# Layer-0 attention loop: two alternating PSUM accumulators for the aggregation product, and a later slot for the layer-0 result store and residual load on the sync queue

A Trainium2 kernel in raw Bass, reviewed for correctness before it was run.

## The reference

~~~python
import numpy as np
import jax
import jax.numpy as jnp
def _softmax(x, axis=-1):
    return jax.nn.softmax(x, axis=axis)
def _gelu(x):
    return jax.nn.gelu(x, approximate=True)
def _silu(x):
    return jax.nn.silu(x)
def _sigmoid(x):
    return jax.nn.sigmoid(x)
def _layernorm(x, axis=-1, eps=1e-05):
    m = jnp.mean(x, axis=axis, keepdims=True)
    v = jnp.var(x, axis=axis, keepdims=True)
    return (x - m) / jnp.sqrt(v + eps)
def _scatter_add(tgt, idx, src, axis=0):
    return tgt.at[idx].add(src)
def _segment_sum(src, seg, n):
    return jax.ops.segment_sum(src, seg, n)
kernel_name = 'mk_adj_preln_d2_adj_r2_1492f6'
def setup_inputs(seed: int=0):
    np.random.seed(seed)
    _w = jnp.asarray
    def _rec_inputs():
        import jax
        import jax.numpy as jnp
        _gk = jax.random.key(seed)
        x = -0.0005207 + 1.001 * jax.random.normal(jax.random.fold_in(_gk, 1), (8192, 128), jnp.float32)
        _a = jax.random.bernoulli(jax.random.fold_in(_gk, 2), 0.000244141, (8192, 8192))
        _a = jnp.logical_or(_a, jnp.swapaxes(_a, -1, -2))
        _a = jnp.logical_or(_a, jnp.eye(8192, dtype=bool))
        _af = _a.astype(jnp.float32)
        adj = _af
        return (x, adj)
    x, adj = _rec_inputs()
    def _L0_gnn_setup():
        import jax, jax.numpy as jnp
        import numpy as np
        NEG_INF = -9000000000000000.0
        ALPHA = 0.2
        key = jax.random.key(seed)
        ks = jax.random.split(key, 8)
        N, F = (4096, 128)
        h = jax.random.normal(ks[0], (N, F), dtype=jnp.float32)
        adj = jax.random.randint(ks[1], (N, N), 0, 2).astype(jnp.float32)
        W = jax.random.normal(ks[2], (F, F), dtype=jnp.float32) * 0.05
        a = jax.random.normal(ks[3], (2 * F, 1), dtype=jnp.float32) * 0.05
        w_ih = jax.random.normal(ks[4], (3 * F, F), dtype=jnp.float32) * 0.05
        w_hh = jax.random.normal(ks[5], (3 * F, F), dtype=jnp.float32) * 0.05
        b_ih = jax.random.normal(ks[6], (3 * F,), dtype=jnp.float32) * 0.05
        b_hh = jax.random.normal(ks[7], (3 * F,), dtype=jnp.float32) * 0.05
        return {'h': h, 'adj': adj, 'W': W, 'a': a, 'w_ih': w_ih, 'w_hh': w_hh, 'b_ih': b_ih, 'b_hh': b_hh}
    _L0_gnn_all = _L0_gnn_setup()
    _L0_gnn_in = {k: v for k, v in _L0_gnn_all.items() if k in ('W', 'a', 'w_ih', 'w_hh', 'b_ih', 'b_hh')}
    del _L0_gnn_all
    def _L1_gnn_setup():
        import jax, jax.numpy as jnp
        import numpy as np
        N_NODES = 8192
        D_FEAT = 128
        key = jax.random.key(seed)
        k1, k2, k3 = jax.random.split(key, 3)
        x = jax.random.normal(k1, (N_NODES, D_FEAT), dtype=jnp.float32)
        adj_matrix = jax.random.uniform(k2, (N_NODES, N_NODES), dtype=jnp.float32) / N_NODES
        W = jax.random.normal(k3, (D_FEAT, D_FEAT), dtype=jnp.float32) / np.sqrt(D_FEAT)
        b = jnp.zeros((D_FEAT,), dtype=jnp.float32)
        return {'x': x, 'adj_matrix': adj_matrix, 'W': W, 'b': b}
    _L1_gnn_all = _L1_gnn_setup()
    _L1_gnn_in = {k: v for k, v in _L1_gnn_all.items() if k in ('W', 'b')}
    del _L1_gnn_all
    return {'x': x, 'adj': adj, 'L0_gnn_W': _L0_gnn_in['W'], 'L0_gnn_a': _L0_gnn_in['a'], 'L0_gnn_w_ih': _L0_gnn_in['w_ih'], 'L0_gnn_w_hh': _L0_gnn_in['w_hh'], 'L0_gnn_b_ih': _L0_gnn_in['b_ih'], 'L0_gnn_b_hh': _L0_gnn_in['b_hh'], 'L1_gnn_W': _L1_gnn_in['W'], 'L1_gnn_b': _L1_gnn_in['b']}
def reference(x, adj, L0_gnn_W, L0_gnn_a, L0_gnn_w_ih, L0_gnn_w_hh, L0_gnn_b_ih, L0_gnn_b_hh, L1_gnn_W, L1_gnn_b):
    import jax
    import jax.numpy as jnp
    def _L0_gnn_ref(h, adj, W, a, w_ih, w_hh, b_ih, b_hh):
        import jax, jax.numpy as jnp
        import numpy as np
        NEG_INF = -9000000000000000.0
        ALPHA = 0.2
        F_out = W.shape[1]
        Wh = h @ W
        src = Wh @ a[:F_out]
        dst = Wh @ a[F_out:]
        e = jax.nn.leaky_relu(src + dst.T, ALPHA)
        att = jnp.where(adj > 0, e, NEG_INF)
        att = jax.nn.softmax(att, axis=1)
        h_prime = att @ Wh
        gi = h_prime @ w_ih.T + b_ih
        gh = h @ w_hh.T + b_hh
        i_r, i_z, i_n = jnp.split(gi, 3, axis=1)
        h_r, h_z, h_n = jnp.split(gh, 3, axis=1)
        r = jax.nn.sigmoid(i_r + h_r)
        z = jax.nn.sigmoid(i_z + h_z)
        n = jnp.tanh(i_n + r * h_n)
        return (1.0 - z) * n + z * h
    def _L1_gnn_ref(x, adj_matrix, W, b):
        import jax, jax.numpy as jnp
        import numpy as np
        N_NODES = 8192
        D_FEAT = 128
        h = jnp.einsum('nd,ed->ne', x, W) + b
        return jnp.matmul(adj_matrix, h)
    h = jnp.maximum(_layernorm(x, axis=-1), 0.0)
    x = x + _L0_gnn_ref(h, adj, L0_gnn_W, L0_gnn_a, L0_gnn_w_ih, L0_gnn_w_hh, L0_gnn_b_ih, L0_gnn_b_hh)
    h = jnp.maximum(_layernorm(x, axis=-1), 0.0)
    x = x + _L1_gnn_ref(h, adj, L1_gnn_W, L1_gnn_b)
    return x
_drawn_inputs = setup_inputs
def setup_inputs(seed=0):
    import zlib
    import numpy as np
    out = dict(_drawn_inputs(seed))
    spreads = {'L1_gnn_b': (0.0, 0.1)}
    factors = {'L0_gnn_a': 8.0, 'L0_gnn_b_hh': 4.693}
    for name, (base, spread) in spreads.items():
        noise = np.random.default_rng([zlib.crc32(name.encode()), seed]).standard_normal(out[name].shape)
        drawn = base * np.exp(spread * noise) if base else spread * noise
        out[name] = jnp.asarray(drawn.astype(out[name].dtype))
    for name, factor in factors.items():
        out[name] = (out[name] * factor).astype(out[name].dtype)
    return out
~~~

## The kernel before

This version passed the check below.

~~~python
from contextlib import ExitStack
import concourse.bass as bass
from concourse import mybir
N = 8192
F = 128
P = 128
NT = N // P
CH = 2048
NC = N // CH
GC = 512
NG = N // GC
GPC = CH // GC
NB = 4
LAG = 2
CREDIT = 1
SLOPE = 0.2
NEG = 9000000000000000.0
LEAST = -3.0e38
EPS = 1e-5
f32 = mybir.dt.float32
ALU = mybir.AluOpType
ACT = mybir.ActivationFunctionType
AX = mybir.AxisListType
def general_path(nc, x, adj, w, a, w_ih, w_hh, b_ih, b_hh, w1, b1, out):
    x_t = x.rearrange("(t p) f -> t p f", p=P)
    out_t = out.rearrange("(t p) f -> t p f", p=P)
    adj_t = adj.rearrange("(t p) n -> t p n", p=P)
    ctx = ExitStack()
    with ctx:
        def sb(name, shape, dt=f32):
            return ctx.enter_context(nc.sbuf_tensor("g_" + name, shape, dt))
        def ps(name):
            return ctx.enter_context(nc.psum_tensor("g_" + name, [P, 512], f32))
        def sem(name):
            return ctx.enter_context(nc.semaphore("g_" + name))
        H = sb("H", [P, NT, F])
        WH = sb("WH", [P, NT, F + 2])
        DB = sb("DB", [P, N])
        A = [sb(f"A{b}", [P, CH]) for b in range(2)]
        Z = [sb(f"Z{b}", [P, N]) for b in range(2)]
        PT = [sb(f"PT{b}", [P, GC]) for b in range(NB)]
        ident = sb("ident", [P, P])
        ones = sb("ones", [1, P])
        wext = sb("wext", [P, F + 2])
        wab = sb("wab", [P, P])
        wT = sb("wT", [P, F])
        w1T = sb("w1T", [P, F])
        acol = sb("acol", [P, 2])
        wihT = sb("wihT", [P, 3 * F])
        whhT = sb("whhT", [P, 3 * F])
        raw = Z[0][:, 0:7 * F].rearrange("p (c f) -> p c f", f=F)
        brow = Z[1][0:1, 0:7 * F]
        bsum = Z[1][0:1, 7 * F:9 * F]
        bias = sb("bias", [P, 4 * F])
        b1b = sb("b1b", [P, F])
        epst = sb("epst", [P, 1])
        stat = sb("stat", [P, 6])
        mv = sb("mv", [P, 2])
        std = sb("std", [P, 1])
        rstd = sb("rstd", [P, 1])
        hs = sb("hs", [P, F])
        xt = sb("xt", [P, F])
        hp = sb("hp", [P, F])
        gT = sb("gT", [P, 2 * F])
        gs = sb("gs", [P, 4 * F])
        rz = sb("rz", [P, 2 * F])
        nn = sb("nn", [P, F])
        tmp = sb("tmp", [P, F])
        x1s = sb("x1s", [P, F])
        ve = sb("ve", [P, 1])
        half = sb("half", [P, 1])
        scol = sb("scol", [P, 1])
        mx4 = sb("mx4", [P, NC])
        mx = sb("mx", [P, 1])
        mxs = sb("mxs", [P, 1])
        nm = sb("nm", [P, 1])
        rs = [sb(f"rs{b}", [P, NC]) for b in range(2)]
        rsum = sb("rsum", [P, 1])
        rden = sb("rden", [P, 1])
        x1_dram = nc.dram_tensor("x_after_layer_0", [N, F], f32)
        x1_t = x1_dram.ap().rearrange("(t p) f -> t p f", p=P)
        TP = [ps(f"TP{b}") for b in range(NB)]
        TG = ps("TG")
        GP = ps("GP")
        OP = ps("OP")
        s_in, s_id, s_tr, s_cp, s_v = (sem(n) for n in ("w_in", "w_id", "w_tr", "w_cp", "w_v"))
        with nc.Block() as block:
            @block.sync
            def _(sp):
                sp.dma_start(H[:, :, :], x.rearrange("(t p) f -> p t f", p=P)).then_inc(s_in, 16)
                sp.dma_start(raw[:, 0, :], w).then_inc(s_in, 16)
                sp.dma_start(raw[:, 1:4, :], w_ih.rearrange("(c p) f -> p c f", p=P)).then_inc(s_in, 16)
                sp.dma_start(raw[:, 4:7, :], w_hh.rearrange("(c p) f -> p c f", p=P)).then_inc(s_in, 16)
                sp.dma_start(w1T[:, :], w1).then_inc(s_in, 16)
                for c in range(2):
                    sp.dma_start(acol[:, c:c + 1], a[c * F:(c + 1) * F, :]).then_inc(s_in, 16)
                sp.dma_start(brow[0:1, 0:3 * F], b_ih.rearrange("(o n) -> o n", o=1)).then_inc(s_in, 16)
                sp.dma_start(brow[0:1, 3 * F:6 * F], b_hh.rearrange("(o n) -> o n", o=1)).then_inc(s_in, 16)
                sp.dma_start(brow[0:1, 6 * F:7 * F], b1.rearrange("(o n) -> o n", o=1)).then_inc(s_in, 16)
            @block.gpsimd
            def _(pool):
                nc.gpsimd.memset(ident[:, :], 0.0).then_inc(s_id, 1)
                nc.gpsimd.memset(ones[:, :], 1.0).then_inc(s_id, 1)
                nc.gpsimd.memset(epst[:, :], EPS).then_inc(s_id, 1)
                nc.gpsimd.memset(half[:, :], -0.5).then_inc(s_id, 1)
                pool.wait_ge(s_id, 4)
                nc.gpsimd.affine_select(out=ident[:, :], in_=ident[:, :], compare_op=ALU.not_equal, fill=1.0,
                                        base=0, pattern=[[-1, P]], channel_multiplier=1).then_inc(s_id, 1)
            @block.tensor
            def _(pe):
                pe.wait_ge(s_in, 160)
                pe.wait_ge(s_id, 5)
                for k in range(8):
                    src = raw[:, k, :] if k < 7 else w1T[:, :]
                    bank = (TP[0], TP[1])[k // 4]
                    ins = nc.tensor.transpose(bank[:, (k % 4) * F:(k % 4 + 1) * F], src, ident[:, :])
                ins.then_inc(s_tr, 1)
                pe.wait_ge(s_cp, 4)
                nc.tensor.matmul(TG[:, 0:2], wT[:, :], acol[:, :], start=True, stop=True).then_inc(s_tr, 1)
                pe.wait_ge(s_v, 1)
                nc.tensor.matmul(GP[:, 0:2 * F], ones[:, :], bsum[0:1, :], start=True, stop=True)
                nc.tensor.matmul(GP[:, 2 * F:3 * F], ones[:, :], brow[0:1, 2 * F:3 * F], start=True, stop=True)
                nc.tensor.matmul(GP[:, 3 * F:4 * F], ones[:, :], brow[0:1, 5 * F:6 * F], start=True, stop=True)
                nc.tensor.matmul(OP[:, 0:F], ones[:, :], brow[0:1, 6 * F:7 * F], start=True,
                                 stop=True).then_inc(s_tr, 1)
            @block.vector
            def _(dve):
                dve.wait_ge(s_in, 160)
                nc.vector.tensor_tensor(bsum[0:1, :], brow[0:1, 0:2 * F], brow[0:1, 3 * F:5 * F], ALU.add).then_inc(s_v, 1)
                dve.wait_ge(s_tr, 1)
                nc.vector.tensor_copy(wT[:, :], TP[0][:, 0:F]).then_inc(s_cp, 1)
                nc.vector.tensor_copy(wihT[:, :], TP[0][:, F:4 * F]).then_inc(s_cp, 1)
                nc.vector.tensor_copy(whhT[:, :], TP[1][:, 0:3 * F]).then_inc(s_cp, 1)
                nc.vector.tensor_copy(w1T[:, :], TP[1][:, 3 * F:4 * F]).then_inc(s_cp, 1)
                nc.vector.tensor_copy(wext[:, 0:F], raw[:, 0, :]).then_inc(s_v, 1)
                dve.wait_ge(s_tr, 2)
                nc.vector.tensor_copy(wext[:, F:F + 2], TG[:, 0:2]).then_inc(s_v, 1)
                nc.vector.tensor_copy(wab[:, :], TG[:, 1:2].to_broadcast([P, P])).then_inc(s_v, 1)
                dve.wait_ge(s_tr, 3)
                nc.vector.tensor_copy(bias[:, :], GP[:, :]).then_inc(s_v, 1)
                nc.vector.tensor_copy(b1b[:, :], OP[:, 0:F]).then_inc(s_v, 1)
        n_dve, n_std, n_hs, n_tr, n_hT, n_mm, n_wh = (
            sem(n) for n in ("n_dve", "n_std", "n_hs", "n_tr", "n_hT", "n_mm", "n_wh"))
        with nc.Block() as block:
            @block.vector
            def _(dve):
                dve.sem_inc(n_wh, CREDIT)
                with dve.Fori(0, NT) as t:
                    nc.vector.bn_stats(stat[:, :], H[:, t, :]).then_inc(n_dve, 1)
                    dve.drain()
                    nc.vector.bn_aggr(mv[:, :], stat[:, :]).then_inc(n_dve, 1)
                    dve.wait_ge(n_std, t + 1)
                    nc.vector.reciprocal(rstd[:, :], std[:, :]).then_inc(n_dve, 1)
                    dve.wait_ge(n_dve, t * 4 + 3)
                    dve.wait_ge(n_tr, CREDIT + t)
                    nc.vector.tensor_scalar(hs[:, :], H[:, t, :], mv[:, 0:1], rstd[:, :], ALU.subtract,
                                            ALU.mult).then_inc(n_dve, 1)
                    dve.wait_ge(n_dve, t * 4 + 4)
                    nc.vector.tensor_scalar(hs[:, :], hs[:, :], 0.0, None, ALU.max).then_inc(n_hs, 1)
                    dve.wait_ge(n_hs, t + 1)
                    nc.vector.tensor_scalar(H[:, t, :], hs[:, :], 1.0, None, ALU.mult)
                    dve.wait_ge(n_mm, CREDIT + t + 1)
                    nc.vector.tensor_scalar(WH[:, t, :], GP[:, 0:F + 2], 1.0, None, ALU.mult)
                    nc.vector.tensor_copy(DB[:, bass.ts(t, P)], GP[:, 2 * F:3 * F]).then_inc(n_wh, 1)
            @block.scalar
            def _(act):
                act.sem_inc(n_hT, CREDIT)
                with act.Fori(0, NT) as t:
                    act.wait_ge(n_dve, t * 4 + 2)
                    nc.scalar.activation(std[:, :], mv[:, 1:2], ACT.Sqrt, bias=epst[:, :]).then_inc(n_std, 1)
                    act.wait_ge(n_tr, CREDIT + t + 1)
                    act.wait_ge(n_mm, CREDIT + t)
                    nc.scalar.activation(gT[:, 0:F], TG[:, 0:F], ACT.Copy).then_inc(n_hT, 1)
            @block.tensor
            def _(pe):
                pe.sem_inc(n_tr, CREDIT)
                pe.sem_inc(n_mm, CREDIT)
                with pe.Fori(0, NT) as t:
                    pe.wait_ge(n_hs, t + 1)
                    pe.wait_ge(n_hT, CREDIT + t)
                    nc.tensor.transpose(TG[:, 0:F], hs[:, :], ident[:, :]).then_inc(n_tr, 1)
                    pe.wait_ge(n_hT, CREDIT + t + 1)
                    pe.wait_ge(n_wh, CREDIT + t)
                    nc.tensor.matmul(GP[:, 0:F + 2], gT[:, 0:F], wext[:, :], start=True, stop=True)
                    nc.tensor.matmul(GP[:, 2 * F:3 * F], wab[:, :], gT[:, 0:F], start=True,
                                     stop=True).then_inc(n_mm, 1)
        a_in = [sem(f"a_in{b}") for b in range(2)]
        a_v = [sem(f"a_v{b}") for b in range(2)]
        a_max = sem("a_max")
        a_ms = sem("a_ms")
        a_x = sem("a_x")
        a_l = sem("a_l")
        a_p = sem("a_p")
        a_tr = sem("a_tr")
        a_pt = sem("a_pt")
        a_mm = sem("a_mm")
        g_v, g_a, g_p, g_r = sem("g_v"), sem("g_a"), sem("g_p"), sem("g_r")
        x_in, x_out = sem("x_in"), sem("x_out")
        KM, KV, KA, KP = 3, 18, 4, 4
        def wait(eng, s, value):
            if not isinstance(value, int) or value > 0:
                eng.wait_ge(s, value)
        def slots(eng, slot, first, last):
            for T in range(first, 3):
                slot(T, T % 2)
            with eng.Fori(0, (NT - 4) // 2) as k:
                for d in range(3, 5):
                    slot(k * 2 + d, d % 2)
            for T in range(NT - 1, last + 1):
                slot(T, T % 2)
        with nc.Block() as block:
            @block.sync
            def _(sp):
                def slot(T, u, static=True):
                    if not (isinstance(T, int) and T >= NT):
                        for c in range(NC):
                            wait(sp, a_v[c % 2], T * 2 + c // 2)
                            sp.dma_start(A[c % 2][:, :], adj_t[T, :, c * CH:(c + 1) * CH]).then_inc(a_in[c % 2], 16)
                    if isinstance(T, int) and T < 2:
                        if T == 0:
                            sp.dma_start(xt[:, :], x_t[0, :, :]).then_inc(x_in, 16)
                        return
                    sp.wait_ge(g_v, (T - 2) * KV + 12)
                    sp.dma_start(x1_t[T - 2, :, :], x1s[:, :]).then_inc(x_out, 16)
                    if not (isinstance(T, int) and T > NT):
                        sp.dma_start(xt[:, :], x_t[T - 1, :, :]).then_inc(x_in, 16)
                slots(sp, slot, 0, NT + 1)
                sp.wait_ge(x_out, NT * 16)
            @block.vector
            def _(dve):
                def mask(e, u, c):
                    b = c % 2
                    if c == 0:
                        wait(dve, a_tr, (e - 1) * NG)
                        nc.vector.tensor_scalar(scol[:, :], WH[:, e, F:F + 1], 1.0, None, ALU.mult)
                    dve.wait_ge(a_in[b], (e * 2 + c // 2 + 1) * 16)
                    nc.vector.tensor_scalar(A[b][:, :], A[b][:, :], 0.0, -NEG, ALU.is_le, ALU.mult)
                    dve.drain()
                    nc.vector.tensor_tensor_reduce(out=Z[u][:, c * CH:(c + 1) * CH], in0=A[b][:, :],
                                                   in1=DB[:, c * CH:(c + 1) * CH], scale=1.0, scalar=LEAST,
                                                   op0=ALU.add, op1=ALU.max,
                                                   accum_out=mx4[:, c:c + 1]).then_inc(a_v[b], 1)
                def maximum(e, u):
                    wait(dve, a_v[1], (e + 1) * 2)
                    nc.vector.tensor_reduce(mx[:, :], mx4[:, :], AX.X, ALU.max).then_inc(a_max, 1)
                def shift(e):
                    dve.wait_ge(a_ms, e + 1)
                    nc.vector.scalar_tensor_tensor(nm[:, :], mxs[:, :], SLOPE, mxs[:, :], ALU.mult,
                                                   ALU.max).then_inc(a_max, 1)
                    dve.wait_ge(a_max, e * KM + 2)
                    nc.vector.tensor_scalar(nm[:, :], nm[:, :], -1.0, None, ALU.mult).then_inc(a_max, 1)
                def leaky(e, u, c):
                    dve.wait_ge(a_x, e * NC + c + 1)
                    z = Z[u][:, c * CH:(c + 1) * CH]
                    nc.vector.scalar_tensor_tensor(z, z, SLOPE, z, ALU.mult, ALU.max).then_inc(a_l, 1)
                def gru(g, part):
                    def after(n):
                        dve.wait_ge(g_v, g * KV + n)
                    def done(ins):
                        ins.then_inc(g_v, 1)
                    if part == 0:
                        dve.wait_ge(a_p, (g + 1) * NC)
                        done(nc.vector.tensor_reduce(rsum[:, :], rs[g_par[0]][:, :], AX.X, ALU.add))
                        after(1)
                        done(nc.vector.reciprocal(rden[:, :], rsum[:, :]))
                        nc.vector.tensor_scalar(hs[:, :], H[:, g, :], 1.0, None, ALU.mult)
                        after(2)
                        dve.wait_ge(a_mm, (g + 1) * NG)
                        done(nc.vector.tensor_scalar(hp[:, :], OP[:, 0:F], rden[:, :], None, ALU.mult))
                    elif part == 1:
                        dve.wait_ge(g_p, g * KP + 2)
                        done(nc.vector.tensor_tensor(gs[:, :], GP[:, :], bias[:, :], ALU.add))
                    elif part == 2:
                        dve.wait_ge(g_a, g * KA + 2)
                        done(nc.vector.tensor_scalar(rz[:, :], rz[:, :], 0.5, 0.5, ALU.mult, ALU.add))
                        after(5)
                        done(nc.vector.tensor_tensor(tmp[:, :], rz[:, 0:F], gs[:, 3 * F:4 * F], ALU.mult))
                        after(6)
                        done(nc.vector.tensor_tensor(tmp[:, :], tmp[:, :], gs[:, 2 * F:3 * F], ALU.add))
                    elif part == 3:
                        dve.wait_ge(g_a, g * KA + 3)
                        done(nc.vector.tensor_tensor(tmp[:, :], hs[:, :], nn[:, :], ALU.subtract))
                        after(8)
                        done(nc.vector.tensor_tensor(tmp[:, :], tmp[:, :], rz[:, F:2 * F], ALU.mult))
                        after(9)
                        done(nc.vector.tensor_tensor(tmp[:, :], tmp[:, :], nn[:, :], ALU.add))
                        after(10)
                        done(nc.vector.tensor_scalar(tmp[:, :], tmp[:, :], 1.0, None, ALU.mult))
                        after(11)
                        dve.wait_ge(x_in, (g + 1) * 16)
                        wait(dve, x_out, g * 16)
                        done(nc.vector.tensor_tensor(x1s[:, :], tmp[:, :], xt[:, :], ALU.add))
                        after(12)
                        done(nc.vector.bn_stats(stat[:, :], x1s[:, :]))
                        dve.drain()
                        done(nc.vector.bn_aggr(mv[:, :], stat[:, :]))
                        after(14)
                        done(nc.vector.tensor_scalar(ve[:, :], mv[:, 1:2], EPS, None, ALU.add))
                    elif part == 4:
                        dve.wait_ge(g_r, g + 1)
                        done(nc.vector.tensor_scalar(hp[:, :], x1s[:, :], mv[:, 0:1], rstd[:, :], ALU.subtract,
                                                     ALU.mult))
                        after(16)
                        done(nc.vector.tensor_scalar(hp[:, :], hp[:, :], 0.0, None, ALU.max))
                    else:
                        dve.wait_ge(g_p, g * KP + 4)
                        done(nc.vector.tensor_tensor(H[:, g, :], GP[:, 0:F], b1b[:, :], ALU.add))
                g_par = [0]
                ORDER = ["v0", "late", "g0", "v1", "v2", "g1", "v3", "max", "g2", "shift", "l0", "l1", "l2", "l3",
                         "g3", "g4"]
                def slot(T, u):
                    has_g = not (isinstance(T, int) and (T < 1 or T > NT))
                    has_e = not (isinstance(T, int) and T > NT - 2)
                    g_par[0] = 1 - u
                    for what in ORDER:
                        if what == "late":
                            if not (isinstance(T, int) and T < 2):
                                gru(T - 2, 5)
                        elif what[0] == "g":
                            if has_g:
                                gru(T - 1, int(what[1]))
                        elif has_e:
                            if what[0] == "v":
                                mask(T + 1, 1 - u, int(what[1]))
                            elif what[0] == "l":
                                leaky(T + 1, 1 - u, int(what[1]))
                            elif what == "max":
                                maximum(T + 1, 1 - u)
                            else:
                                shift(T + 1)
                for T in range(-1, 0):
                    slot(T, 1)
                slots(dve, slot, 0, NT + 1)
            @block.gpsimd
            def _(pool):
                def step(g):
                    pool.wait_ge(g_v, g * KV + 15)
                    nc.gpsimd.tensor_tensor(rstd[:, :], ve[:, :], half[:, :], ALU.pow).then_inc(g_r, 1)
                with pool.Fori(0, NT) as g:
                    step(g)
            @block.scalar
            def _(act):
                def add(e, u, c):
                    act.wait_ge(a_v[c % 2], e * 2 + c // 2 + 1)
                    z = Z[u][:, c * CH:(c + 1) * CH]
                    nc.scalar.activation(z, z, ACT.Identity, bias=scol[:, :]).then_inc(a_x, 1)
                def add_max(e):
                    act.wait_ge(a_max, e * KM + 1)
                    nc.scalar.activation(mxs[:, :], mx[:, :], ACT.Identity, bias=scol[:, :]).then_inc(a_ms, 1)
                def exp(e, u, c):
                    act.wait_ge(a_l, e * NC + c + 1)
                    if c == 0:
                        act.wait_ge(a_max, (e + 1) * KM)
                    z = Z[u][:, c * CH:(c + 1) * CH]
                    nc.scalar.activation(z, z, ACT.Exp, bias=nm[:, :], accum_out=rs[u][:, c:c + 1]).then_inc(a_p, 1)
                def copy(T, c):
                    act.wait_ge(a_tr, T * NG + c + 1)
                    wait(act, a_mm, T * NG + c + 1 - NB)
                    nc.scalar.activation(PT[c % NB][:, :], TP[c % NB][:, :], ACT.Copy).then_inc(a_pt, 1)
                def gru(g, part):
                    if part == 0:
                        act.wait_ge(g_p, g * KP + 1)
                        nc.scalar.activation(gT[:, :], TG[:, 0:2 * F], ACT.Copy).then_inc(g_a, 1)
                    elif part == 1:
                        act.wait_ge(g_v, g * KV + 4)
                        nc.scalar.activation(rz[:, :], gs[:, 0:2 * F], ACT.Tanh, scale=0.5).then_inc(g_a, 1)
                    elif part == 2:
                        act.wait_ge(g_v, g * KV + 7)
                        nc.scalar.activation(nn[:, :], tmp[:, :], ACT.Tanh).then_inc(g_a, 1)
                    else:
                        act.wait_ge(g_p, g * KP + 3)
                        nc.scalar.activation(gT[:, 0:F], TG[:, 0:F], ACT.Copy).then_inc(g_a, 1)
                PLAN = {0: ["late"], 3: ["x0"], 4: ["g0"], 5: ["x1"], 7: ["g1"], 8: ["x2"], 9: ["m", "x3"], 10: ["g2"],
                        12: ["e0"], 13: ["e1"], 15: ["e2", "e3"]}
                def slot(T, u):
                    has_t = not (isinstance(T, int) and (T < 0 or T > NT - 1))
                    has_g = not (isinstance(T, int) and (T < 1 or T > NT))
                    has_e = not (isinstance(T, int) and T > NT - 2)
                    for c in range(NG):
                        if has_t:
                            copy(T, c)
                        for what in PLAN.get(c, []):
                            if what == "late":
                                if not (isinstance(T, int) and T < 2):
                                    gru(T - 2, 3)
                            elif what[0] == "g" and has_g:
                                gru(T - 1, int(what[1]))
                            elif what == "m" and has_e:
                                add_max(T + 1)
                            elif what[0] == "x" and has_e:
                                add(T + 1, 1 - u, int(what[1]))
                            elif what[0] == "e" and has_e:
                                exp(T + 1, 1 - u, int(what[1]))
                slot(-1, 1)
                slots(act, slot, 0, NT + 1)
            @block.tensor
            def _(pe):
                def transposes(T, u, c):
                    if c % GPC == 0:
                        pe.wait_ge(a_p, T * NC + c // GPC + 1)
                    wait(pe, a_pt, T * NG + c + 1 - NB)
                    for k in range(4):
                        j = 4 * c + k
                        ins = nc.tensor.transpose(TP[c % NB][:, k * P:(k + 1) * P], Z[u][:, j * P:(j + 1) * P],
                                                  ident[:, :])
                    ins.then_inc(a_tr, 1)
                def product(T, c):
                    if c == 0:
                        wait(pe, g_v, (T - 1) * KV + 3)
                    pe.wait_ge(a_pt, T * NG + c + 1)
                    for k in range(4):
                        j = 4 * c + k
                        ins = nc.tensor.matmul(OP[:, 0:F], PT[c % NB][:, k * P:(k + 1) * P], WH[:, j, 0:F],
                                               start=(j == 0), stop=(j == NT - 1))
                    ins.then_inc(a_mm, 1)
                def gru(g, part):
                    if part == 0:
                        pe.wait_ge(g_v, g * KV + 3)
                        nc.tensor.transpose(TG[:, 0:F], hp[:, :], ident[:, :])
                        nc.tensor.transpose(TG[:, F:2 * F], hs[:, :], ident[:, :]).then_inc(g_p, 1)
                    elif part == 1:
                        pe.wait_ge(g_a, g * KA + 1)
                        nc.tensor.matmul(GP[:, 0:3 * F], gT[:, 0:F], wihT[:, :], start=True, stop=False)
                        nc.tensor.matmul(GP[:, 0:2 * F], gT[:, F:2 * F], whhT[:, 0:2 * F], start=False, stop=False)
                        nc.tensor.matmul(GP[:, 3 * F:4 * F], gT[:, F:2 * F], whhT[:, 2 * F:3 * F], start=False,
                                         stop=True).then_inc(g_p, 1)
                    elif part == 2:
                        pe.wait_ge(g_v, g * KV + 17)
                        nc.tensor.transpose(TG[:, 0:F], hp[:, :], ident[:, :]).then_inc(g_p, 1)
                    else:
                        pe.wait_ge(g_a, g * KA + 4)
                        nc.tensor.matmul(GP[:, 0:F], gT[:, 0:F], w1T[:, :], start=True, stop=True).then_inc(g_p, 1)
                PLAN = {0: (2, 2), 1: (2, 3), 3: (1, 0), 5: (1, 1)}
                def slot(T, u):
                    has_t = not (isinstance(T, int) and T > NT - 1)
                    for c in range(NG):
                        if has_t:
                            transposes(T, u, c)
                            if c >= LAG:
                                product(T, c - LAG)
                        if c in PLAN:
                            back, part = PLAN[c]
                            if not isinstance(T, int) or 0 <= T - back < NT:
                                gru(T - back, part)
                    if has_t:
                        for c in range(NG - LAG, NG):
                            product(T, c)
                slots(pe, slot, 0, NT + 1)
        l_in, l_x = [sem(f"l_in{b}") for b in range(2)], [sem(f"l_x{b}") for b in range(2)]
        l_tr, l_pt, l_mm, l_o = sem("l_tr"), sem("l_pt"), sem("l_mm"), sem("l_o")
        l_out = [sem(f"l_out{b}") for b in range(2)]
        OB = [OP, GP]
        xin = [gs[:, 0:F], gs[:, F:2 * F]]
        ot = [gs[:, 2 * F:3 * F], gs[:, 3 * F:4 * F]]
        with nc.Block() as block:
            def pairs(eng, slot):
                for T in range(2):
                    slot(T, T, 0)
                with eng.Fori(1, NT // 2) as k:
                    for d in range(2):
                        slot(k * 2 + d, d, k)
            @block.sync
            def _(sp):
                def slot(T, u, n):
                    wait(sp, l_tr, (T - 1) * NG)
                    sp.dma_start(Z[u][:, :], adj_t[T, :, :], max_dma_last_dim=8192).then_inc(l_in[u], 16)
                    wait(sp, l_o, T - 1)
                    sp.dma_start(xin[u], x1_t[T, :, :]).then_inc(l_x[u], 16)
                pairs(sp, slot)
            @block.tensor
            def _(pe):
                def slot(T, u, n):
                    def product(c):
                        pe.wait_ge(l_pt, T * NG + c + 1)
                        if c == 0:
                            wait(pe, l_o, T - 1)
                        for k in range(4):
                            j = 4 * c + k
                            ins = nc.tensor.matmul(OB[u][:, 0:F], PT[c % NB][:, k * P:(k + 1) * P], H[:, j, :],
                                                   start=(j == 0), stop=(j == NT - 1))
                        ins.then_inc(l_mm, 1)
                    for c in range(NG):
                        if c == 0:
                            pe.wait_ge(l_in[u], (n + 1) * 16)
                        wait(pe, l_pt, T * NG + c + 1 - NB)
                        for k in range(4):
                            j = 4 * c + k
                            ins = nc.tensor.transpose(TP[c % NB][:, k * P:(k + 1) * P], Z[u][:, j * P:(j + 1) * P],
                                                      ident[:, :])
                        ins.then_inc(l_tr, 1)
                        if c >= LAG:
                            product(c - LAG)
                    for c in range(NG - LAG, NG):
                        product(c)
                pairs(pe, slot)
            def copies(eng, half, write):
                def slot(T, u, n):
                    for c in range(NG):
                        eng.wait_ge(l_tr, T * NG + c + 1)
                        wait(eng, l_mm, T * NG + c + 1 - NB)
                        write(PT[c % NB][:, :], TP[c % NB][:, :]).then_inc(l_pt, 1)
                return slot
            @block.scalar
            def _(act):
                pairs(act, copies(act, 0, lambda o, i: nc.scalar.activation(o, i, ACT.Copy)))
            @block.vector
            def _(dve):
                def slot(T, u, n):
                    dve.wait_ge(l_mm, (T + 1) * NG)
                    dve.wait_ge(l_x[u], (n + 1) * 16)
                    wait(dve, l_out[u], n * 16)
                    nc.vector.tensor_tensor(ot[u], OB[u][:, 0:F], xin[u], ALU.add).then_inc(l_o, 1)
                pairs(dve, slot)
            @block.gpsimd
            def _(pool):
                def slot(T, u, n):
                    pool.wait_ge(l_o, T + 1)
                    pool.wait_ge(s_id, 1)
                    pool.dma_start(out_t[T, :, :], ot[u]).then_inc(l_out[u], 16)
                pairs(pool, slot)
                for b in range(2):
                    pool.wait_ge(l_out[b], NT // 2 * 16)
_INS = ['x', 'adj', 'L0_gnn_W', 'L0_gnn_a', 'L0_gnn_w_ih', 'L0_gnn_w_hh', 'L0_gnn_b_ih', 'L0_gnn_b_hh',
        'L1_gnn_W', 'L1_gnn_b']
_OUTS = [((8192, 128), 'float32')]
def kernel(**inputs):
    import numpy as _np
    import concourse.bacc as _bacc
    from concourse import mybir as _mybir
    from concourse.bass_utils import run_bass_kernel_spmd as _run
    nc = _bacc.Bacc("TRN2", target_bir_lowering=False, num_devices=1)
    arrays, args = {}, []
    for name in _INS:
        arr = _np.ascontiguousarray(inputs[name])
        arrays[f"in_{name}_dram"] = arr
        args.append(nc.dram_tensor(f"in_{name}_dram", arr.shape, _mybir.dt.from_np(arr.dtype),
                                   kind="ExternalInput").ap())
    for i, (shape, dtype) in enumerate(_OUTS):
        dt = _mybir.dt.from_np(_np.dtype(dtype))
        args.append(nc.dram_tensor(f"out_{i}_dram", shape, dt, kind="ExternalOutput").ap())
    general_path(nc, *args)
    r = _run(nc, [arrays], core_ids=[0])
    return r.results[0]["out_0_dram"]
~~~

## The change

The attention product of row tile T now accumulates in `ACC[T % 2]`, so the tensor engine can begin the next tile's product while the vector engine still has to read the previous sum. The wait at the start of each product therefore moves back one more tile. On the sync queue, the store of `x1s` and the load of the next `xt` come one slot later, so adjacency loads for the next tile are not held behind the GRU of a recent tile. The arithmetic is unchanged.

~~~diff
--- before.py
+++ after.py
@@ -82,8 +82,10 @@
         TP = [ps(f"TP{b}") for b in range(NB)]
         TG = ps("TG")
         GP = ps("GP")
         OP = ps("OP")
+        OQ = ps("OQ")
+        ACC = [OP, OQ]
         s_in, s_id, s_tr, s_cp, s_v = (sem(n) for n in ("w_in", "w_id", "w_tr", "w_cp", "w_v"))
         with nc.Block() as block:
             @block.sync
             def _(sp):
@@ -215,17 +217,17 @@
                     if not (isinstance(T, int) and T >= NT):
                         for c in range(NC):
                             wait(sp, a_v[c % 2], T * 2 + c // 2)
                             sp.dma_start(A[c % 2][:, :], adj_t[T, :, c * CH:(c + 1) * CH]).then_inc(a_in[c % 2], 16)
-                    if isinstance(T, int) and T < 2:
+                    if isinstance(T, int) and T < 3:
                         if T == 0:
                             sp.dma_start(xt[:, :], x_t[0, :, :]).then_inc(x_in, 16)
                         return
-                    sp.wait_ge(g_v, (T - 2) * KV + 12)
-                    sp.dma_start(x1_t[T - 2, :, :], x1s[:, :]).then_inc(x_out, 16)
-                    if not (isinstance(T, int) and T > NT):
-                        sp.dma_start(xt[:, :], x_t[T - 1, :, :]).then_inc(x_in, 16)
-                slots(sp, slot, 0, NT + 1)
+                    sp.wait_ge(g_v, (T - 3) * KV + 12)
+                    sp.dma_start(x1_t[T - 3, :, :], x1s[:, :]).then_inc(x_out, 16)
+                    if not (isinstance(T, int) and T > NT + 1):
+                        sp.dma_start(xt[:, :], x_t[T - 2, :, :]).then_inc(x_in, 16)
+                slots(sp, slot, 0, NT + 2)
                 sp.wait_ge(x_out, NT * 16)
             @block.vector
             def _(dve):
                 def mask(e, u, c):
@@ -265,9 +267,9 @@
                         done(nc.vector.reciprocal(rden[:, :], rsum[:, :]))
                         nc.vector.tensor_scalar(hs[:, :], H[:, g, :], 1.0, None, ALU.mult)
                         after(2)
                         dve.wait_ge(a_mm, (g + 1) * NG)
-                        done(nc.vector.tensor_scalar(hp[:, :], OP[:, 0:F], rden[:, :], None, ALU.mult))
+                        done(nc.vector.tensor_scalar(hp[:, :], ACC[g_par[0]][:, 0:F], rden[:, :], None, ALU.mult))
                     elif part == 1:
                         dve.wait_ge(g_p, g * KP + 2)
                         done(nc.vector.tensor_tensor(gs[:, :], GP[:, :], bias[:, :], ALU.add))
                     elif part == 2:
@@ -403,15 +405,15 @@
                         j = 4 * c + k
                         ins = nc.tensor.transpose(TP[c % NB][:, k * P:(k + 1) * P], Z[u][:, j * P:(j + 1) * P],
                                                   ident[:, :])
                     ins.then_inc(a_tr, 1)
-                def product(T, c):
-                    if c == 0:
-                        wait(pe, g_v, (T - 1) * KV + 3)
+                def product(T, u, c):
+                    if c == 0 and not (isinstance(T, int) and T < 2):
+                        pe.wait_ge(g_v, (T - 2) * KV + 3)
                     pe.wait_ge(a_pt, T * NG + c + 1)
                     for k in range(4):
                         j = 4 * c + k
-                        ins = nc.tensor.matmul(OP[:, 0:F], PT[c % NB][:, k * P:(k + 1) * P], WH[:, j, 0:F],
+                        ins = nc.tensor.matmul(ACC[u][:, 0:F], PT[c % NB][:, k * P:(k + 1) * P], WH[:, j, 0:F],
                                                start=(j == 0), stop=(j == NT - 1))
                     ins.then_inc(a_mm, 1)
                 def gru(g, part):
                     if part == 0:
@@ -436,16 +438,16 @@
                     for c in range(NG):
                         if has_t:
                             transposes(T, u, c)
                             if c >= LAG:
-                                product(T, c - LAG)
+                                product(T, u, c - LAG)
                         if c in PLAN:
                             back, part = PLAN[c]
                             if not isinstance(T, int) or 0 <= T - back < NT:
                                 gru(T - back, part)
                     if has_t:
                         for c in range(NG - LAG, NG):
-                            product(T, c)
+                            product(T, u, c)
                 slots(pe, slot, 0, NT + 1)
         l_in, l_x = [sem(f"l_in{b}") for b in range(2)], [sem(f"l_x{b}") for b in range(2)]
         l_tr, l_pt, l_mm, l_o = sem("l_tr"), sem("l_pt"), sem("l_mm"), sem("l_o")
         l_out = [sem(f"l_out{b}") for b in range(2)]
~~~

## The check

The check is the build for the chip, then a run in the instruction-level simulator with its race detector on. The run must end, and the outputs must be finite and agree with the reference within bounds. The ways it can end:

A. it passes
B. a data race: two accesses to the same memory (SBUF, PSUM or DRAM) that nothing orders, a PSUM bank conflict among them
C. a semaphore race: a wait that different increments can meet, or an increment or clear that is not ordered with a wait and can change what the wait sees
D. deadlock or hang: instructions wait on each other for ever, whether the build finds the cycle, the simulator stops, or the run times out
E. NaN or inf turns up in an output or on the way
F. wrong values: finite, but they differ from the reference by more than the check allows
G. a read of memory that was never written or still holds another tile's data, or an access out of bounds
H. the build refuses the kernel: no space, an operand or instruction that the hardware rules do not allow, or a check of the builder such as low-precision accumulation
I. the chip stops the program with an error

## The review, before the run

**PSUM space.** Each tensor is `[P, 512]` f32, which is 2 KiB per partition, or one bank. `TP` takes four and `TG`, `GP`, `OP` and `OQ` one each. That makes eight of eight, so it fits with nothing spare.

**Accumulator parity.**
- PE writes `ACC[u]` with u = T % 2. In the loop T = 2k+d and u = d % 2, so the parities agree.
- DVE slot T runs `gru(T - 1, 0)` with `g_par[0] = 1 - u`, which is (T-1) % 2.
- `start=(j == 0)` opens each sum in its own bank, so neither group clears the other's bits.

**Accumulator ordering.**
- Read after write: `dve.wait_ge(a_mm, (g + 1) * NG)`. Only PE increments `a_mm`, in order, so running ahead cannot satisfy the wait early.
- Write after read: `pe.wait_ge(g_v, (T - 2) * KV + 3)`. The third increment of part 0 is the `hp` instruction that reads `ACC`. Tiles 0 and 1 are the first users and need no wait.
- A DVE read of one accumulator beside PE writes to the other touches different banks.

**What the old PE wait also protected.** `gru(T-1, 0)` at c = 3 still waits for `g * KV + 3` before it writes `TG`, and `GP` is written only later. The newly freed work is `product(T, 0)`, `transposes(T, 3)` and `product(T, 1)`. These touch `PT`, `TP`, `WH`, `ACC[u]`, `Z[u]` and `ident`. `PT` and `TP` keep their `a_pt` and `a_mm` waits, `Z[u]` keeps its `a_p` wait, and `WH` and `ident` are constant in this block.

**Sync queue counts.**
- Stores run at T = 3..66 (`slots(sp, slot, 0, NT + 2)`): 64 stores of tiles 0..63, matching `sp.wait_ge(x_out, NT * 16)`.
- `xt` loads run at T = 0 and T = 3..65: tiles 0 and 1..63, also 64. T = 66 skips the load through `T > NT + 1`.
- Adjacency loads still stop at T = 63.
- The indices `T - 3` and `T - 2` start at 0 and 1 and end at 63.

**Reuse of `x1s` and `xt`.** `g_v` step 12 is the add that reads `xt` and writes `x1s`. Sync waits for `(T - 3) * KV + 12`, then stores tile T-3 and overwrites `xt` with tile T-2. The next add waits for `x_in` at `(g + 1) * 16` and `x_out` at `g * 16`. At most one DMA per semaphore is in flight.

**Deadlock.** This is the place that deserves the least trust, because the store now sits behind later adjacency loads.
- DVE slot g+1 needs in part 3 the load of `xt` tile g, issued in sync slot g+2.
- That slot's loads c = 2 and c = 3 first need `a_v` at (g+2)*2+1, which `mask(g+2)` chunks 0 and 1 supply.
- Both run in DVE slot g+1, and `ORDER` puts v0 and v1 before g3, so sync is released in time.
- The following `g_v` wait concerns `gru(g-1, 3)`, done in DVE slot g.
- Chunk v0 itself needs sync to have left slot g+1, whose wait names `gru(g-2, 3)`, finished in DVE slot g-1.
- Start: `gru(1, 3)` in DVE slot 2 uses sync slot 3, which needs `a_v[0]` at 7, given by `mask(3, 0)` in that same slot 2.
- End: `gru(61, 3)` in DVE slot 62 uses sync slot 63, which needs `mask(63)` v0 and v1 from the same slot. Slots 64 to 66 load no adjacency.
- The PE wait only became weaker, so it adds no cycle.

**Other.** Both call sites pass the new `u` argument. The layer-1 block has its own `product` and accumulates only in `OP` and `GP`, after the block boundary. Dtypes, shapes and numerics are unchanged, and no read precedes its first write.

Chances: A 93%, B 2%, C 1%, D 1.5%, E 0.3%, F 0.8%, G 0.3%, H 0.8%, I 0.3%.
Forecast: A

## The result

The version passed the check.

## Which parts matter

Each of these was run through the same check:

- the change without its part at lines 223 to 269 (from `sp.wait_ge(g_v, (T - 2) * KV + 12)`) of the kernel before: failed with a data race ("PsumBankConflict: PSUM bank conflict (core 0): DVE READ(g_OP) and the earlier PE WRITE(g_OP) both use PSUM bank 6, partitions 0-31, and nothing orders them: the earlier instruction is PE instruction #492 and engine DVE is only synchronized with PE instructions through #476. Two engines may not access one 2048-byte PSUM bank within the same 32-partition quadrant at the same time, reads included and whether or not their bytes overlap (here partitions 0-127 on PE and 0-127 on DVE): the bank is one single-ported RAM per partition and the hardware does not ar")

## Why

The version passed. What follows explains why from the code; one run with a part left out decides one point.

**Accumulator read and write.** PE sums tile T into `ACC[u]` with u = T % 2. DVE reads tile g = T-1 from `ACC[g_par[0]]`, where `g_par[0] = 1 - u`, so both name the same bank. The read comes after the sum through `dve.wait_ge(a_mm, (g + 1) * NG)`, and only PE increments `a_mm`. The next write to that bank belongs to tile g+2. It waits in `pe.wait_ge(g_v, (T - 2) * KV + 3)`, and the third `g_v` step of a tile is the `hp` instruction that reads the bank.

**The run that decides.** Without the part at lines 223 to 269, DVE again reads `OP` for every tile, while PE alternates banks and waits only for tile T-2. The reads of even tiles stay covered. For g = 1, DVE reads `OP` once `a_mm` reaches 2*NG. Tile 2's product waits for `g_v` to reach 3, and the last `g_v` wait on PE before it, in `gru(0, 2)`, asks for 17; both are steps of tile 0. Nothing orders the two, and the tool reported a PSUM bank conflict between "DVE READ(g_OP) and the earlier PE WRITE(g_OP)". So the relaxed PE wait is safe only together with the alternating read. Even without the overlap, an odd tile would have read the wrong sum (not run).

**What else the old PE wait covered.** `gru(T-1, 0)` on PE keeps its own `pe.wait_ge(g_v, g * KV + 3)` before it writes `TG`. That count also lies after the last `g_v` step of the tile before, which reads `GP`, so the `GP` matmuls of part 1 stay ordered.

**Sync queue.** The store, the load and the range moved together. Stores run at T = 3..66 and give 64 increments of 16, which `sp.wait_ge(x_out, NT * 16)` needs. Loads of `xt` run at T = 0 and T = 3..65, also 64. Had the range stayed at `NT + 1`, the store of tile 63 would be missing and the final wait would hang (not run).

**Why one slot of delay does not deadlock.** In code order, DVE slot g+1 runs v0 and v1, which are `mask(g+2)` chunks 0 and 1, before g3, which is `gru(g, 3)`. `gru(g, 3)` waits for `xt` of tile g, loaded at the end of sync slot g+2. Sync gets through its adjacency loads once a_v[0] and a_v[1] reach (g+2)*2+1, which those earlier masks supply; the `g_v` wait after them names a step of `gru(g-1, 3)`, from DVE slot g.

A second slot of delay would break this (not run). Sync slot g+3 needs `mask(g+3)` chunk 0, which stands in DVE slot g+2, after `gru(g, 3)`. DVE would wait for sync and sync for DVE.

**Banks.** Four `TP`, `TG`, `GP`, `OP` and `OQ` are eight tensors of 2 KiB per partition, all eight banks. A ninth would not fit (not run).

**Not settled.** The left-out part holds both the DVE read and the sync edits. The tool named only `g_OP`, so that run says nothing of the sync shift by itself. The `T < 3` test stands at line 219, outside the stated range; if it stayed, the sync slots of that run were also mismatched. No time was shown for either version, so whether the change is faster is open.

## On a chip

The Trainium skill's page "PSUM — Partial Sum Buffer" says that the chip neither arbitrates nor stalls on a bank collision but reports an error and may return wrong data, so the waits on `a_mm` and `g_v` must hold there as they do in the simulator. Nothing shown is a run on a chip, and nothing shown measures the overlap that the second accumulator is meant to buy.

## The review in hindsight

The review forecast A and was right. Two steps decided it. The first paired the parity of `ACC[u]` with `g_par[0] = 1 - u` and with the third `g_v` step. The left-out run confirms how much hangs on that pair: with the read back on `OP`, the wait for tile T-2 no longer covers the reads of odd tiles.

The second step was the deadlock trace of the sync queue, which placed v0 and v1 before g3 in `ORDER` and checked the start and the end of the range. That trace shows release in time but stops short of saying that the margin is exactly one slot, which the same counting gives.

There is no error in the steps that carry the forecast.

## What to carry to other kernels

When a buffer is doubled, the writer's index, the reader's index and the reuse wait form one change: the run that kept the new writer and wait but not the new reader failed with a bank conflict. Check that the count in the relaxed wait belongs to the instruction that reads that very copy, or to a later compute instruction of the same engine. Treat an overlap of two engines on one PSUM bank within a 32-partition quadrant as an error even where the bytes differ, as the tool message states.
